# A change to a kernel

A Trainium2 kernel in raw Bass. Each change is traced through the code before it is run; then its result is given, and at the end why.

## The inputs

From the reference program:

~~~python
kernel_name = 'mk_gnn_ffn_d1_gnn_r32_fc9f8d'
~~~

The reference program's inputs, by name, type and shape:

~~~text
x: float32 [3125, 256]
src: int32 [53125]
dst: int32 [53125]
edge_attr3_3x1: float32 [53125, 3, 1]
edge_attr3_5x1: float32 [53125, 5, 1]
edge_attr_64: float32 [53125, 64]
edge_weight1: float32 [53125, 1]
L0_gnn_W_down: float32 [256, 64]
L0_gnn_b_down: float32 [64]
L0_gnn_W_up0: float32 [64, 128]
L0_gnn_b_up0: float32 [128]
L0_gnn_W_up1: float32 [64, 128]
L0_gnn_W_uph: float32 [64, 128]
L0_gnn_W_n1: float32 [384, 256]
L0_gnn_b_n1: float32 [256]
L0_gnn_ln_g: float32 [256]
L0_gnn_ln_b: float32 [256]
L0_gnn_W_n2: float32 [256, 256]
L0_gnn_b_n2: float32 [256]
L0_ffn_W1: float32 [256, 1024]
L0_ffn_b1: float32 [1024]
L0_ffn_Wg: float32 [1024, 8]
L0_ffn_bg: float32 [8]
L0_ffn_Wd: float32 [8, 1024, 256]
L0_ffn_bd: float32 [8, 256]
~~~

## The kernel

This version passes the check below. Parts that the changes do not touch are left out, as marked.

~~~python
import concourse.bass as bass
from concourse import mybir
from contextlib import ExitStack
F32 = mybir.dt.float32
BF16 = mybir.dt.bfloat16
I32 = mybir.dt.int32
ALU = mybir.AluOpType
ACT = mybir.ActivationFunctionType
AX = mybir.AxisListType
N, D, P, E = 3125, 256, 64, 53125
HID, NE = 1024, 8
S3, S5 = 3, 5
PLANES = 1 + S3 + S5
LN_EPS = 1e-5
L = 128
NT = -(-N // L)
# ... lines 17 to 23 stand in the diff
SLOTS = 3
CAP = SLOTS * L
STEP = 8
# ... lines 27 to 29 left out
TILES = CHUNKS * CHUNK
NSUB = TILES // STEP
E_PAD = TILES * L
REC = P + PLANES + 1
R_FAC, R_LOC = P, P + PLANES
ROWS = NB * CAP
BASE_MAX = (NT - 1) * L
MREC = 2 * D + 2
MSLOTS = (N - NE) // L + NE
MSURE = NT // 4 * 4
TAG = 4096
# ... lines 41 to 47 stand in the diff
XBATCH = -(-NT // STEP)
DEPTH = 8
def gnn_moe(nc, x, src, dst, dst_row, dst_at, sph_b, sph_a, rbf, fac, w_down, b_down, w_up0, b_up0, w_up1, w_uph,
            w_n1, b_n1, ln_g, ln_b, w_n2, b_n2, w1, b1, wg, bg, wd, bd, out):
    ctx = ExitStack()
    with ctx:
        def sb(name, shape, dt=F32):
            return ctx.enter_context(nc.sbuf_tensor(name, shape, dt))
        def sem(name):
            return ctx.enter_context(nc.semaphore(name))
        table = nc.dram_tensor("pair_table", [NT * L, P], F32, kind="Internal").ap()
        table3 = nc.dram_tensor("pair_table_parts", [NT * L, 3 * P], BF16, kind="Internal").ap()
        srt = nc.dram_tensor("sorted_edges", [ROWS, REC], F32, kind="Internal").ap()
# ... lines 61 to 64 left out
        arena = sb("arena", [L, 20920])
        work = sb("work", [L, WORK])
        at = 0
# ... lines 68 to 78 left out
        tab3 = early(3 * NT * P // 2).bitcast(BF16).rearrange("p (t j c) -> p t j c", j=3, c=P)
        rest = early(STEP * P).rearrange("p (t c) -> p t c", c=P)
        xn = [early(D).rearrange("p (k d) -> p k d", k=2) for _ in range(2)]
        dstw, ovr, capf = early(TILES), early(TILES), early(TILES)
        dup = dstw
        pairf, val, inv, posb = (early(TILES) for _ in range(4))
        shr = early(TILES).bitcast(I32)
        xst = early(NT * 6).rearrange("p (t s) -> p t s", s=6)
        zcols = ROWS * REC // L // ZREPS
# ... lines 88 to 95 stand in the diff
            at += 2 * SLOTS * REC
        oh6 = []
        for n in range(2):
            oh6.append(arena[:, at:at + 2 * SLOTS * W].rearrange("p (s w) -> p s w", w=W))
            at += 2 * SLOTS * W
        assert at <= 20920
        wd_sb = arena[:, 0:NE * HID // L * D]
        bd_sb = arena[:, NE * HID // L * D:(NE * HID // L + NE) * D]
        at = 0
        def take(n):
            nonlocal at
            at += n
            return work[:, at - n:at]
# ... lines 109 to 113 left out
        keyf = take(TILES)
# ... lines 115 to 118 left out
        prod = take(CHUNK * NKP).rearrange("p (t k) -> p t k", k=NKP)
        nbase, basef = take(NSUB), take(NSUB)
        basei = take(NSUB).bitcast(I32)
        posf = take(TILES)
        posi, cnt_i, cnt_s, rank_i = ([take(CHUNK).bitcast(I32) for _ in range(2)] for _ in range(4))
        rsum = [take(CHUNK) for _ in range(2)]
        assert at <= WORK
        none = sb("none", [1, NK])
        at = 0
# ... lines 128 to 134 stand in the diff
        ht = [take(D).rearrange("p (k n) -> p k n", k=2) for _ in range(2)]
        hx = [take(D).rearrange("p (k n) -> p k n", k=2) for _ in range(2)]
        hh = take(HID).rearrange("p (j n) -> p j n", j=HID // L)
        at_ohs = at
        assert at_ohs >= at_rec
        ohs = [take(2 * SLOTS * BW).rearrange("p (s k w) -> p s k w", k=PLANES, w=W) for _ in range(2)]
        lg = take(NT * NE).rearrange("p (t e) -> p t e", e=NE)
        assert at <= WORK
        at = at_ohs
# ... lines 144 to 146 left out
        at = 0
        le = take(NT * NE).rearrange("p (t e) -> p t e", e=NE)
        ohx, cum, sel = (take((NE + 1) * NT).rearrange("p (e t) -> p e t", t=NT) for _ in range(3))
        zer = take((NE + 1) * NT)
        kcm = take(MSLOTS * NE).rearrange("p (k e) -> p k e", e=NE)
        tix, eix, pad, mpos = (take(NT) for _ in range(4))
        cnt, slf, csl, off = (take(NE + 1) for _ in range(4))
        kex = take(MSLOTS)
        cni, kei, kused, mpi = (take(n).bitcast(I32) for n in (NE + 1, MSLOTS, MSLOTS, NT))
# ... lines 156 to 162 stand in the diff
            return arena[:, at - n:at]
        sp_rbf, sp_x, sp_pair = tail(P), tail(P), tail(P)
        sp_fac = tail(PLANES)
        sp_oh = tail(W)
# ... lines 167 to 173 stand in the diff
        lowb = sb("lowb", [L, L], BF16)
        uppb = sb("uppb", [L, L], BF16)
        keys = sb("keys", [L, NK], BF16)
        keysf = sb("keysf", [L, NB])
        iota_w = sb("iota_w", [L, W])
        wdn = sb("wdn", [L, 2, P])
        bdn_bc = sb("bdn_bc", [L, P])
        bdn_col = sb("bdn_col", [L, 1])
        wup = sb("wup", [L, 3, L])
        bup = sb("bup", [L, 1])
# ... lines 184 to 203 left out
        sp_eq = [sb(f"sp_eq{n}", [L, 1]) for n in range(2)]
# ... lines 205 to 208 left out
        nmr = sb("nmr", [L, NT])
        m1 = sb("m1", [L, NT])
        tok = sb("tok", [L, NT])
        e9 = sb("e9", [L, NE + 1])
        kio = sb("kio", [L, MSLOTS])
        oix = [sb(f"oix{n}", [L, 1], I32) for n in range(4)]
        ps = [ctx.enter_context(nc.psum_tensor(f"bank{n}", [L, 512], F32)) for n in range(8)]
        names = """turns ld_idx ld_edge ld_w0 ld_w ld_late zfill zfill_m zeros_set msets consts tbl_out v
# ... lines 217 to 223 stand in the diff
            sp_ld sp_ix sp_gx sp_v sp_in sp_ps sp_add agg_zero sp_a sp_b""".split()
        s = {n: sem(n) for n in names}
        ld_x = [sem(f"ld_x{n}") for n in range(XGRP + 1)]
# ... lines 227 to 230 left out
        ld_ring = [sem(f"ld_ring{n}") for n in range(RING)]
# ... lines 232 to 251 left out
        def stages(bucket, stage, loop):
            def step(n_, i, half):
                for q in range(4):
                    if n_ is None or 4 * n_ + q < PAIRS:
                        bucket(i, 4 * half + q)
                    for lag, run, over in stage[q]:
                        if n_ is None or 0 <= n_ - lag < NT + over:
                            run(2 * i + half - lag, (half - lag) % 2)
            for n_ in range(DEPTH // 2 * 2 + 2):
                step(n_, n_ // 2, n_ % 2)
            with loop(DEPTH // 2 + 1, (NT - 1) // 2) as i:
                step(None, i, 0)
                step(None, i, 1)
            for n_ in range((NT - 1) // 2 * 2, NT + DEPTH):
                step(n_, n_ // 2, n_ % 2)
# ... lines 267 to 284 left out
        def _(sp):
            sp.dma_start(srci[:, :], src).then_inc(s["ld_idx"], 16)
            sp.dma_start(dsti[:, :], dst).then_inc(s["ld_idx"], 16)
            sp.dma_start(basei[:, :], dst_at.broadcast_to([L, NSUB])).then_inc(s["ld_idx"], 16)
            for g in range(XGRP):
                t0, t1 = g * XGRP, min((g + 1) * XGRP, NT - 1)
                sp.dma_start(res[:, t0:t1, :], x[t0 * L:t1 * L, :].rearrange("(t p) d -> p t d", p=L)).then_inc(ld_x[g], 16)
            sp.wait_ge(s["msets"], 1)
            sp.dma_start(res[0:N_TAIL, NT - 1, :], x[N_FULL:N, :]).then_inc(ld_x[XGRP], 16)
            sp.dma_start(facs, fac).then_inc(s["ld_edge"], 16)
            sp.dma_start(sph3, sph_a).then_inc(s["ld_edge"], 16)
            sp.dma_start(sph5, sph_b).then_inc(s["ld_edge"], 16)
            def load_rows(i, par):
                c = 2 * i + par
                if not (isinstance(i, int) and i == 0):
                    sp.wait_ge(s["gx_read"], 2 * c - 2)
                sp.dma_start(rb[par].rearrange("p h t c -> p h (t c)"),
                             rbf.rearrange("(h p t) c -> p h (t c)", p=L, t=STEP)[:, bass.ds(2 * c, 2), :]).then_inc(ld_rb[par], 16)
            def load_near(i, n):
                h = 4 * i + n
                if not (isinstance(i, int) and i == 0):
                    sp.wait_ge(s["abs_v"], h - 3)
                sp.dma_start(near[n], dst_row[bass.ds(h, 1), :].broadcast_to([L, SUB])).then_inc(ld_near[n], 16)
            def load_window(i, n):
                h = 4 * i + n
                lo = sp.value_load(basei[0:1, bass.ds(h, 1)], min_val=0, max_val=BASE_MAX)
                if not (isinstance(i, int) and i == 0):
                    sp.wait_ge(s["gx_ps"], h - 3)
                sp.dma_start(xwin[n], table3[bass.ds(lo, L), :].rearrange("p (j c) -> p j c", j=3)).then_inc(ld_xw[n], 16)
# ... lines 314 to 317 left out
            sp.wait_ge(s["base_set"], 1)
            sp.wait_ge(s["tbl3_out"], 16)
            for n in range(4):
                load_window(0, n)
            with sp.Fori(1, CHUNKS // 2) as i:
                for par in range(2):
                    load_near(i, 2 * par)
                    load_near(i, 2 * par + 1)
                    load_window(i, 2 * par)
                    load_window(i, 2 * par + 1)
# ... lines 328 to 339 stand in the diff
                        sp.wait_ge(s["sp_v"], 2 * (h * STEP + t))
                    sp.dma_start(sp_rbf, rbf.rearrange("(h p t) c -> p h t c", p=L, t=STEP)[:, bass.ds(h, 1), t, :]
                                 .rearrange("p h c -> p (h c)")).then_inc(s["sp_ld"], 16)
                for t in range(STEP):
                    spill_rows(0, t)
                with sp.Fori(1, NSUB) as h:
                    for t in range(STEP):
                        spill_rows(h, t)
            choose(sp, lambda: buckets(sp, load_bucket), general)
            sp.wait_ge(s["nx_ready"], NT)
            sp.dma_start(bd_sb, bd.rearrange("(a e) d -> a (e d)", a=1).broadcast_to([L, NE * D])).then_inc(s["ld_late"], 16)
# ... lines 351 to 353 left out
            sp.wait_ge(s["tok_out"], 16 * NT)
            def load_tile(i, j):
                sp.wait_ge(s["my_sb"], i * 4 + j + 1)
                sp.dma_start(mr[j][:, :], msrt[bass.ds((i * 4 + j) * L, L), :]).then_inc(ld_mr[j], 16)
# ... lines 358 to 360 left out
            sp.wait_ge(s["moe_rdy"], 1)
# ... lines 362 to 365 left out
        def _(gp):
            gp.iota(keysf[:, :], pattern=[[1, NB]], base=0, channel_multiplier=0, allow_small_or_imprecise_dtypes=True).then_inc(s["consts"], 1)
            gp.iota(iota_w[:, :], pattern=[[1, W]], base=0, channel_multiplier=0, allow_small_or_imprecise_dtypes=True).then_inc(s["consts"], 1)
# ... lines 369 to 393 left out
            def spill_gather(c):
                wait_apart(gp, s["sp_ix"], c + 1)
                gp.indirect_dma_start(out=sp_x, out_offset=None, in_=table[:, :],
                                      in_offset=bass.IndirectOffsetOnAxis(ap=sp_idx[:, 0:1], axis=0)).then_inc(s["sp_gx"], 16)
            def roots(n):
                with gp.Fori(0, n) as i:
                    wait_apart(gp, s["ln_m"], 2 * i + 2)
                    gp.tensor_scalar(v2[:, :], mv2[:, :, 1], LN_EPS, None, ALU.add).then_inc(s["ln_e"], 1)
                    wait_apart(gp, s["ln_e"], i + 1)
                    gp.tensor_tensor(r2[:, :], v2[:, :], minus_half[:, :], ALU.pow).then_inc(s["ln_r"], 1)
# ... lines 404 to 431 left out
        def _(act):
# ... lines 433 to 439 left out
            for h in range(2):
                for k, m in enumerate((w_up0, w_up1, w_uph)):
                    loads.append((wup[h * P:(h + 1) * P, k, :], m))
            for o, a in early_loads:
                act.dma_start(o, a).then_inc(s["ld_w0"], 16)
            act.wait_ge(s["zeros_set"], 1)
            for g in range(XGRP + 1):
# ... lines 447 to 453 stand in the diff
                act.wait_ge(s["xn_read"], t + 1)
                act.activation(xnt[:, t, :, :], ps[1 + t % 2][:, 0:D].rearrange("p (k n) -> p k n", k=2), ACT.Copy).then_inc(s["xt_sb"], 1)
# ... lines 456 to 458 left out
            def picks(i, n):
                h = 4 * i + n
                act.wait_ge(ld_near[n], 16 * i + 16)
                if not (isinstance(i, int) and i == 0 and n < 2):
                    act.wait_ge(s["pick_v"], h - 1)
                act.activation(away[n % 2], near[n], ACT.Abs, bias=nbase[:, bass.ds(h, 1)]).then_inc(s["abs_v"], 1)
# ... lines 465 to 467 left out
                act.activation(pick[n].rearrange("p t e -> p (t e)"), away[n % 2], ACT.Relu, bias=1.0, scale=-1.0).then_inc(s["pick_v"], 1)
            def turned_xt(g):
                t0, t1 = g * STEP, min((g + 1) * STEP, NT)
                act.wait_ge(s["pt_ps"], g + 1)
                act.activation(xT[:, 4 * t0:4 * t1, :], ps[3 + g % 2][:, 0:(t1 - t0) * 4 * W].rearrange("p (q w) -> p q w", w=W),
                               ACT.Identity, bias=bdn_col[:, :]).then_inc(s["pt_sb"], 1)
# ... lines 474 to 494 left out
            with act.Fori(1, CHUNKS // 2) as i:
# ... lines 496 to 500 left out
            def take_sums(i, j):
                if j % 2 == 0:
                    return
# ... lines 504 to 519 stand in the diff
                act.activation(hs[par], u[par], ACT.Silu).then_inc(s["sil_out"], 1)
            def turned_h(t, par):
                act.wait_ge(s["th_ps"], t + 1 + 2)
                act.activation(ht[par], ps[5][:, 0:D].rearrange("p (k n) -> p k n", k=2), ACT.Copy).then_inc(s["th_sb"], 1)
            def turned_x(t, par):
                act.wait_ge(s["tx_ps"], t + 1 + 2)
                act.activation(hx[par], ps[5][:, 0:D].rearrange("p (k n) -> p k n", k=2), ACT.Copy).then_inc(s["tx_sb"], 1)
            def gathered(t, par):
                act.wait_ge(s["g4_ps"], t + 1 + 1)
                act.activation(g4[:, :], ps[5][:, D:D + L], ACT.Copy).then_inc(s["g4_sb"], 1)
            def gelus(bank, out_, lo):
                for m in range(HALF):
                    done = act.activation(out_[:, lo + m, :], ps[bank][:, m * L:(m + 1) * L], ACT.Gelu, bias=b1c[:, lo + m:lo + m + 1])
                return done
            def gelu(h):
                def run(t, par):
                    act.wait_ge(s["h_ps"], 2 * t + h + 1)
                    act.wait_ge(s["g4_ps"], t + 1)
# ... lines 538 to 549 stand in the diff
                          zeros_m[:, :].unsqueeze(1).broadcast_to([L, 2 * (MSLOTS + 1), MREC // 2])).then_inc(s["zfill_m"], 16)
            choose(act, fused, general)
            act.wait_ge(s["ex_in"], 1)
# ... lines 553 to 556 left out
            def gelu_m(t, par):
                act.wait_ge(s["mh_ps"], t + 1)
                act.wait_ge(s["my_ps"], t + 1)
# ... lines 560 to 566 left out
            where = last_tiles(act)
            for k in range(MSURE - 2, MSLOTS):
                where(k, lambda: gelu_m(k, k % 2))
# ... lines 570 to 576 stand in the diff
                for k in range(2):
                    done = nc.tensor.transpose(ps[par][:, k * L:(k + 1) * L], src_[:, k * L:(k + 1) * L], ident[:, :])
                return done
# ... lines 580 to 600 left out
            def proj_t(g):
                t0, t1 = g * STEP, min((g + 1) * STEP, NT)
                if g >= 2:
                    pe.wait_ge(s["pt_sb"], g - 1)
# ... lines 605 to 611 stand in the diff
            pe.wait_ge(s["base_ready"], 1)
            nc.tensor.matmul(rank, onesf[0:1, :], none[:, :], start=True, stop=True)
            def count(m, par, k):
# ... lines 615 to 654 left out
            def sums(i, j):
                o, b = j % 2, i * RING + j
                pe.wait_ge(ld_ring[j], 16 * i + 16)
                pe.wait_ge(s["ohs_ready"], b + 1 + 2)
                if j % 2 == 0:
                    pe.wait_ge(s["agg_sb"], i * (RING // 2) + j // 2 + 1)
                for c in range(SLOTS):
                    for h in range(2):
                        done = nc.tensor.matmul(ps[0][h * P:(h + 1) * P, o * BW:(o + 1) * BW], ring[j][:, h, c, 0:P],
# ... lines 664 to 689 stand in the diff
                pe.wait_ge(s["y_read"], t + 1)
                if alone:
                    pe.wait_ge(s["g_read"], t + 3)
                for k in range(2):
                    done = nc.tensor.matmul(ps[4][:, 0:D], ht[par][:, k, :], wn2[:, k, :], start=(k == 0), stop=(k == 1))
                done.then_inc(s["y_ps"], 1)
            def hidden(out_, a, lo):
                for m in range(HALF):
                    for k in range(2):
                        done = nc.tensor.matmul(out_[:, m * L:(m + 1) * L], w1_sb[:, k, (lo + m) * L:(lo + m + 1) * L],
                                                a[:, k, :], start=(k == 0), stop=(k == 1))
                return done
            def turn_x(t, par, alone=0):
                pe.wait_ge(s["xf_ready"], t + 1)
                pe.wait_ge(s["th_sb"], (min(t + 2, NT) if isinstance(t, int) else t + 2 - alone) + 1)
                if not alone and not (isinstance(t, int) and t < 2):
                    pe.wait_ge(s["g4_sb"], t)
                turn(xf[par], 5).then_inc(s["tx_ps"], 1)
            def lift(h):
                def run(t, par):
                    pe.wait_ge(s["tx_sb"], t + 1 + 2)
                    pe.wait_ge(s["h_sb"], 2 * t + h + 1)
                    hidden(ps[6 + h], hx[par], h * HALF).then_inc(s["h_ps"], 1)
                return run
# ... lines 714 to 720 stand in the diff
                    done = nc.tensor.matmul(ps[5][g:g + L // 4, D:D + L], wgs[:, m, :], hh[:, m, :], start=(m < 4), stop=(m >= 4))
                done.then_inc(s["g4_ps"], 1)
            def logits(t, par, alone=0):
                pe.wait_ge(s["g4_sb"], t + 1 + 1)
                pe.wait_ge(s["y_read"], (min(t + 3, NT) if isinstance(t, int) else t + 3 - 2 * alone) + 1)
# ... lines 726 to 733 stand in the diff
                for h in range(2):
                    done = nc.tensor.matmul(ps[0][h * P:(h + 1) * P, 0:BW], sp_pair, sp_ohs[h].rearrange("p k w -> p (k w)"), start=True, stop=True)
                done.then_inc(s["sp_ps"], 1)
            def general():
                pe.wait_ge(s["pt_sb"], XBATCH)
                with pe.Fori(0, TILES) as c:
# ... lines 740 to 748 stand in the diff
                    lift(0)(t, par)
                    lift(1)(t, par)
                    gate(t, par, alone=1)
                    logits(t, par, alone=1)
# ... lines 753 to 771 left out
            def expert(i, j):
# ... lines 773 to 779 left out
                done.then_inc(s["my_ps"], 1)
# ... lines 781 to 795 left out
        def _(dve):
# ... lines 797 to 814 left out
            dve.tensor_scalar(uppb[:, :], lowf[:, :], -1.0, 1.0, ALU.mult, ALU.add).then_inc(s["base_ready"], 1)
# ... lines 816 to 820 left out
            dve.tensor_scalar(dsti, srci, W - 1, None, ALU.bitwise_and).then_inc(v, 1)
# ... lines 822 to 824 left out
            dve.tensor_scalar(srci, srci, W.bit_length() - 1, None, ALU.logical_shift_right).then_inc(v, 1)
            dve.wait_ge(v, own())
            dve.tensor_copy(locf, dsti)
            dve.tensor_copy(keyf, srci).then_inc(v, 1)
# ... lines 829 to 835 left out
            dve.tensor_scalar(inv, shr, 1.0 / HIGH - 1.0, 1.0, ALU.mult, ALU.add).then_inc(v, 1)
# ... lines 837 to 841 left out
            for d in range(1, STEP):
                dve.tensor_tensor(rows3[2][:, :, d:], rows3[0][:, :, d:], rows3[0][:, :, 0:STEP - d], ALU.is_equal).then_inc(v, 1)
                dve.wait_ge(v, own())
                dve.tensor_tensor(rows3[1][:, :, d:], rows3[1][:, :, d:], rows3[2][:, :, d:], ALU.add).then_inc(v, 1)
                dve.wait_ge(v, own())
            dve.wait_ge(s["msets"], 2)
            def guess(y, v_, var, sm, base):
                dve.tensor_scalar(v_, var, LN_EPS, None, ALU.add).then_inc(sm, 1)
# ... lines 850 to 852 left out
                dve.tensor_scalar(y.bitcast(I32), y.bitcast(I32), -1.0, RSQRT, ALU.mult, ALU.add).then_inc(sm, 1)
                dve.wait_ge(sm, base + 3)
            def rsqrt(y, v_, a, var, sm, base):
                guess(y, v_, var, sm, base)
                for n_ in range(3):
# ... lines 858 to 861 left out
                    dve.scalar_tensor_tensor(y, a, 1.5, y, ALU.add, ALU.mult).then_inc(sm, 1)
# ... lines 863 to 878 left out
            def take_tab(g):
                t0, t1 = g * STEP, min((g + 1) * STEP, NT)
                dve.wait_ge(s["pr_ps"], t1)
                dve.tensor_tensor(tab[:, t0:t1, :], ps[3 + g % 2][:, 0:(t1 - t0) * P].rearrange("p (t c) -> p t c", c=P),
                                  bdn_bc[:, :].unsqueeze(1).broadcast_to([L, t1 - t0, P]), ALU.add).then_inc(s["tab_v"], 1)
                dve.wait_ge(s["tab_v"], 4 * g + 1)
                dve.tensor_copy(tab3[:, t0:t1, 0, :], tab[:, t0:t1, :]).then_inc(s["tab_v"], 1)
                dve.wait_ge(s["tab_v"], 4 * g + 2)
                dve.tensor_tensor(rest[:, 0:t1 - t0, :], tab[:, t0:t1, :], tab3[:, t0:t1, 0, :], ALU.subtract).then_inc(s["tab_v"], 1)
                dve.wait_ge(s["tab_v"], 4 * g + 3)
                dve.tensor_copy(tab3[:, t0:t1, 1, :], rest[:, 0:t1 - t0, :]).then_inc(s["tab_v"], 1)
                dve.wait_ge(s["tab_v"], 4 * g + 4)
                dve.tensor_tensor(tab3[:, t0:t1, 2, :], rest[:, 0:t1 - t0, :], tab3[:, t0:t1, 1, :], ALU.subtract).then_inc(s["tab_sb"], 1)
# ... lines 892 to 924 left out
            def edge_rows(i, par):
# ... lines 926 to 941 left out
                dve.tensor_tensor(posf[:, cols], rank_i[par], posb[:, cols], ALU.add).then_inc(s["rank_v"], 1)
# ... lines 943 to 945 left out
                dve.scalar_tensor_tensor(posi[par], ovr[:, cols], float(1 << 20), posf[:, cols], ALU.mult, ALU.add).then_inc(s["pos_ready"], 1)
# ... lines 947 to 953 left out
            def add_x(t):
                row = res[:, bass.ds(t, 1), :].rearrange("p a d -> p (a d)")
                dve.tensor_scalar(row, row, r1[:, bass.ds(t, 1)], nmr[:, bass.ds(t, 1)], ALU.mult, ALU.add).then_inc(s["x_up"], 1)
# ... lines 957 to 983 left out
            dve.tensor_reduce(flaw[:, 2:3], dstw, AX.X, ALU.min).then_inc(v, 1)
# ... lines 985 to 988 left out
            dve.tensor_reduce(mxo[:, :], flaw[:, 0:3], AX.X, ALU.max).then_inc(s["sum_in"], 1)
            dve.wait_ge(s["ld_w"], 16 * 17)
            dve.wait_ge(s["x_up"], NT)
            dve.tensor_tensor(res[:, :, :], res[:, :, :], bn2[:, :].unsqueeze(1).broadcast_to([L, NT, D]), ALU.add)
            dve.wait_ge(s["sum_ps"], 1)
# ... lines 994 to 1000 stand in the diff
                dve.wait_ge(ld_ring[j], 16 * i + 16)
                slots = ring[j].rearrange("p m s r -> p (m s) r")
                dve.tensor_tensor(oh6[o], slots[:, :, R_LOC:R_LOC + 1].broadcast_to([L, 2 * SLOTS, W]),
                                  iota_w[:, :].unsqueeze(1).broadcast_to([L, 2 * SLOTS, W]), ALU.is_equal).then_inc(s["oh_w"], 1)
                dve.wait_ge(s["oh_w"], b + 1)
                dve.wait_ge(s["agg_ps"], b + 1 + RING - 2)
                dve.tensor_tensor(ohs[o], oh6[o].unsqueeze(2).broadcast_to([L, 2 * SLOTS, PLANES, W]),
                                  slots[:, :, R_FAC:R_FAC + PLANES].unsqueeze(3).broadcast_to([L, 2 * SLOTS, PLANES, W]),
                                  ALU.mult).then_inc(s["ohs_ready"], 1)
            def next_hot(i, j):
                if not isinstance(i, int) or i * RING + j + 1 < PAIRS:
                    hot(i + (j + 1) // RING, (j + 1) % RING)
            def pairx(t, par, general=False):
# ... lines 1014 to 1029 stand in the diff
                    t, par = h
                    dve.wait_ge(s["n1_ps"], t + 1 + 2)
                    dve.wait_ge(s["sil_out"], t + 1)
                    dve.tensor_tensor(u[par], ps[3][:, 0:D], bn1[:, :], ALU.add).then_inc(s["n1_read"], 1)
                if g:
                    take_g(*g)
                if f:
                    t, par = f
                    row = res[:, bass.ds(t, 1), :].rearrange("p a d -> p (a d)")
                    dve.wait_ge(s["y_ps"], t + 1)
                    dve.tensor_tensor(row, row, ps[4][:, 0:D], ALU.add).then_inc(s["y_read"], 1)
                if h:
                    t, par = h
                    dve.wait_ge(s["n1_read"], t + 1 + 1)
                    dve.bn_stats(st[0][:, :], u[par]).then_inc(sm, 1)
                if f:
                    t, par = f
                    wait_apart(dve, s["y_read"], t + 1 + 1)
                    dve.bn_stats(st[1][:, :], row).then_inc(sm, 1)
# ... lines 1049 to 1051 left out
                if h:
                    dve.bn_aggr(mv2[:, 0, :], st[0][:, :]).then_inc(s["ln_m"], 1)
                if f:
                    dve.bn_aggr(mv2[:, 1, :], st[1][:, :]).then_inc(s["ln_m"], 1)
                if not (h and f):
                    dve.sem_inc(s["ln_m"], 1)
                dve.wait_ge(s["ln_m"], 2 * n_ + 2)
# ... lines 1059 to 1063 left out
            def rows_out(n_, h, f):
                wait_apart(dve, s["ln_v"], 3 * n_ + 3)
                dve.wait_ge(s["ln_r"], n_ + 1)
                if h:
                    t, par = h
                    dve.scalar_tensor_tensor(u[par], u[par], r2[:, 0:1], bet[:, :], ALU.mult, ALU.add).then_inc(s["sil_in"], 1)
                if f:
                    t, par = f
                    row = res[:, bass.ds(t, 1), :].rearrange("p a d -> p (a d)")
                    dve.wait_ge(s["tx_ps"], t + 1)
                    dve.tensor_scalar(xf[par], row, mv2[:, 1, 0:1], r2[:, 1:2], ALU.subtract, ALU.mult).then_inc(s["xf_ready"], 1)
                    dve.tensor_scalar(hid[:, bass.ds(t, 1), :].rearrange("p a d -> p (a d)"), row, mv2[:, 1, 0:1], r2[:, 1:2],
                                      ALU.subtract, ALU.mult).then_inc(s["hid_v"], 1)
                    dve.wait_ge(s["hid_v"], t + 1)
                if h:
                    dve.wait_ge(s["sil_in"], h[0] + 1)
            def there(t, par):
                return (t, par) if not isinstance(t, int) or 0 <= t < NT else None
            def norm_in(t, par):
                if not isinstance(t, int) or t < NT + 2:
# ... lines 1084 to 1086 left out
            def norm_out(t, par):
                rows_out(t, there(t, par), there(t - 2, par))
            def take_g(t, par):
# ... lines 1090 to 1096 stand in the diff
                dve.tensor_scalar(sp_idx[:, :], col(dstf), 1.0, None, ALU.mult).then_inc(s["sp_ix"], 1)
                dve.tensor_scalar(sp_fac[:, 0:1], col(facs), 1.0, None, ALU.mult)
                dve.tensor_scalar(sp_fac[:, 1:1 + S3], sph3[:, bass.ds(c, 1), :].rearrange("p a s -> p (a s)"), col(facs), None, ALU.mult)
                dve.tensor_scalar(sp_fac[:, 1 + S3:PLANES], sph5[:, bass.ds(c, 1), :].rearrange("p a s -> p (a s)"), col(facs), None, ALU.mult)
                dve.tensor_scalar(sp_oh, iota_w[:, :], col(locf), None, ALU.is_equal).then_inc(s["sp_v"], 1)
                dve.wait_ge(s["sp_v"], 2 * c + 1)
                dve.wait_ge(s["sp_ld"], 16 * c + 16)
# ... lines 1104 to 1113 stand in the diff
                        done = dve.tensor_scalar(sp_key[h], sp_oh, sp_eq[h][:, :], None, ALU.mult)
                    done.then_inc(s["sp_b"], 1)
                    dve.wait_ge(s["sp_b"], n_ + 1)
                    for h in range(2):
                        done = dve.tensor_tensor(sp_ohs[h], sp_key[h].unsqueeze(1).broadcast_to([L, PLANES, W]),
# ... lines 1119 to 1127 stand in the diff
                with dve.Fori(0, TILES) as c:
# ... lines 1129 to 1136 stand in the diff
                    take_g(t, par)
                tiles(dve, NT, tile)
            def fast():
# ... lines 1140 to 1142 left out
            dve.wait_ge(s["g_read"], NT + 3)
# ... lines 1144 to 1147 left out
            dve.tensor_reduce(m1[:, :], lg[:, :, :], AX.X, ALU.max).then_inc(v, 1)
# ... lines 1149 to 1153 left out
            dve.scalar_tensor_tensor(lg[:, :, :], lg[:, :, :], -float(NE), e9[:, 0:NE].unsqueeze(1).broadcast_to([L, NT, NE]),
                                     ALU.mult, ALU.add).then_inc(v, 1)
            dve.wait_ge(v, own())
            dve.tensor_reduce(eix[:, :], lg[:, :, :], AX.X, ALU.min).then_inc(v, 1)
            dve.wait_ge(v, own())
            dve.tensor_scalar(eix[:, :], eix[:, :], float(NE), None, ALU.add).then_inc(v, 1)
            dve.tensor_scalar(pad[:, :], tok[:, :], float(N), None, ALU.is_ge).then_inc(v, 1)
            own()
            dve.wait_ge(v, own())
            dve.tensor_scalar(tix[:, :], eix[:, :], -1.0, float(NE), ALU.mult, ALU.add).then_inc(v, 1)
# ... lines 1164 to 1166 left out
            dve.tensor_tensor(eix[:, :], eix[:, :], tix[:, :], ALU.add).then_inc(v, 1)
            dve.wait_ge(v, own())
            keys3 = [L, NE + 1, NT]
            dve.tensor_tensor(ohx[:, :, :], eix[:, :].unsqueeze(1).broadcast_to(keys3), e9[:, :].unsqueeze(2).broadcast_to(keys3),
                              ALU.is_equal).then_inc(s["ohx_ready"], 1)
            dve.tensor_scalar(recs[:, :, 2 * D + 1], tok[:, :], -1.0, float(TAG), ALU.mult, ALU.add)
            dve.wait_ge(s["ex_out"], 1)
            dve.tensor_reduce(m1[:, :], le[:, :, :], AX.X, ALU.add).then_inc(v, 1)
# ... lines 1175 to 1179 left out
            dve.tensor_tensor_scan(flat, ps[7][:, 0:cells], zer[:, :], 0.0, ALU.add, ALU.add).then_inc(v, 1)
# ... lines 1181 to 1189 left out
            dve.tensor_scalar(cni[:, :], cnt[:, :], float(L - 1), None, ALU.add).then_inc(v, 1)
# ... lines 1191 to 1195 left out
            dve.tensor_tensor_scan(csl[:, :], slf[:, :], zer[:, 0:NE + 1], 0.0, ALU.add, ALU.add).then_inc(v, 1)
# ... lines 1197 to 1203 left out
            dve.tensor_tensor(cum[:, :, :], cum[:, :, :], ps[6][:, 0:cells].rearrange("p (e t) -> p e t", t=NT), ALU.add).then_inc(v, 1)
            dve.wait_ge(v, own())
            dve.tensor_tensor(cum[:, :, :], cum[:, :, :], off[:, :].unsqueeze(2).broadcast_to(keys3), ALU.add).then_inc(v, 1)
# ... lines 1207 to 1209 left out
            dve.tensor_reduce(mpos[:, :], sel[:, :, :].rearrange("p e t -> p t e"), AX.X, ALU.add).then_inc(v, 1)
# ... lines 1211 to 1216 left out
            dve.tensor_reduce(kex[:, :], kcm[:, :, :], AX.X, ALU.add).then_inc(v, 1)
# ... lines 1218 to 1220 left out
            def finish(i, j, first=False):
# ... lines 1222 to 1227 left out
                dve.wait_ge(s["my_ps"], t + 1 + 2)
                dve.tensor_tensor(yo[par], ps[6 + par][:, 0:D], bd_sb[:, bass.ds(ex * D, D)], ALU.add).then_inc(s["my_v"], 1)
                dve.wait_ge(s["my_v"], t + 1)
                dve.scalar_tensor_tensor(yo[par], yo[par], mr[j][:, 2 * D:2 * D + 1], mr[j][:, D:2 * D],
                                         ALU.mult, ALU.add).then_inc(s["my_sb"], 1)
# ... lines 1233 to 1278 left out
~~~

## The check

Each version is built for the chip and then run in the instruction-level simulator with its race detector on. The run must end, and the outputs must be finite and agree with the reference within bounds. A version can fail by a data race, a semaphore race, a deadlock, NaN or inf, wrong values, a read of memory that it has not written, or a refusal by the build. The simulator fills memory that was never written with NaN and refuses most reads of bytes that still belong to an earlier tile.

## Change 1, to the kernel above

~~~diff
--- before.py
+++ after.py
@@ -17,7 +17,7 @@
 N_FULL = N // L * L
 N_TAIL = N - N_FULL
 W = 16
-NB = -(-N // (2 * W)) * 2
+NB = NT * (L // W)
 PAIRS = NB // 2
 NK, NKP = PAIRS + 1, PAIRS + 2
 HIGH = 1 << 12
@@ -41,7 +41,7 @@
 HALF = HID // L // 2
 RING = 8
 RSQRT = float(0x5f3759df)
-ZREPS = 84
+ZREPS = 80
 WORK = 10632
 BW = PLANES * W
 XGRP = 5
@@ -88,8 +88,8 @@
         assert at + zcols <= 20920
         zeros = arena[:, 20920 - zcols:20920]
         xnt = hid.rearrange("p t (k n) -> p t k n", k=2)
-        agg = arena[:, 0:(PAIRS + 2) * BW].rearrange("p (q s w) -> p q s w", s=PLANES, w=W)
-        at = (PAIRS + 2) * BW
+        agg = arena[:, 0:PAIRS * BW].rearrange("p (q s w) -> p q s w", s=PLANES, w=W)
+        at = PAIRS * BW
         ring = []
         for n in range(RING):
             ring.append(arena[:, at:at + 2 * SLOTS * REC].rearrange("p (m s r) -> p m s r", m=2, r=REC))
@@ -128,7 +128,7 @@
         nx = [take(4 * BW) for _ in range(2)]
         sq = [take(2 * 8 * 4 * W).rearrange("p (h s n) -> p h s n", h=2, s=8) for _ in range(2)]
         at_node = at
-        node = [take(3 * L).rearrange("p (k q h w) -> p k q h w", k=3, q=4, h=2) for _ in range(2)]
+        node = [take(3 * L).rearrange("p (k n) -> p k n", k=3) for _ in range(2)]
         u = [take(D) for _ in range(2)]
         xf = [take(D) for _ in range(2)]
         hs = [take(D) for _ in range(2)]
@@ -156,7 +156,7 @@
         assert at <= at_node
         hh2 = [hh, work[:, at:at + HID].rearrange("p (j n) -> p j n", j=HID // L)]
         assert at + HID <= at_node
-        at = (PAIRS + 2) * BW
+        at = PAIRS * BW
         def tail(n):
             nonlocal at
             at += n
@@ -167,7 +167,7 @@
         sp_key = [tail(W) for _ in range(2)]
         sp_ohs = [tail(BW).rearrange("p (k w) -> p k w", w=W) for _ in range(2)]
         zeros_m = sb("zeros_m", [L, MREC // 2])
-        xT = sb("xT", [L, PAIRS + 2, W])
+        xT = sb("xT", [L, PAIRS, W])
         ident = sb("ident", [L, L])
         onesf = sb("onesf", [L, L])
         lowf = sb("lowf", [L, L])
@@ -217,7 +217,7 @@
             xn_ready xn_read xt_sb pr_ps tab_v tab_sb tbl3_out x_up pt_ps pt_sb
             oh_ready rank_done rank_read base_ready base_set abs_v pick_v gx_ps gx_read flds_v flds_a place_v rank_v pos_ready sum_in sum_ps spill_set
             oh_w ohs_ready agg_ps agg_sb
-            nx_ready up_ps up_sb red_sb n1_ps n1_read ln_m ln_e ln_r ln_v hid_v sil_in sil_out th_ps th_sb y_ps y_read
+            nx_ready up_ps left_sb up_sb red_sb n1_ps n1_read ln_m ln_e ln_r ln_v hid_v sil_in sil_out th_ps th_sb y_ps y_read
             xf_ready tx_ps tx_sb h_ps h_sb g4_ps g4_sb g_ps g_read
             ex_in ex_out ohx_ready rk_ps tok_rdy moe_rdy tok_out
             mt_ps mt_sb mh_ps mh_sb my_ps my_v my_sb
@@ -328,12 +328,12 @@
                     load_rows(i, par)
             for par in range(2):
                 sp.wait_ge(scat[par], CHUNK * 16 * (CHUNKS // 2))
-            by_pair = srt.rearrange("(b m p s) r -> b p m s r", b=PAIRS, m=2, s=SLOTS)
+            by_pair = srt.rearrange("(t m q p s) r -> t q p m s r", t=NT, m=2, q=4, s=SLOTS)
             def load_bucket(i, j):
                 b = i * RING + j
                 if not (isinstance(i, int) and i == 0):
                     sp.wait_ge(s["agg_ps"], b + 1)
-                sp.dma_start(ring[j], by_pair[bass.ds(b, 1), :, :, :, :].rearrange("b p m s r -> (b p) m s r")).then_inc(ld_ring[j], 16)
+                sp.dma_start(ring[j], by_pair[bass.ds(2 * i + j // 4, 1), j % 4, :, :, :, :].rearrange("t p m s r -> (t p) m s r")).then_inc(ld_ring[j], 16)
             def general():
                 def spill_rows(h, t):
                     if not (isinstance(h, int) and h == 0 and t == 0):
@@ -447,7 +447,7 @@
                 act.wait_ge(ld_x[g], 16)
             act.dma_start(srt.rearrange("(p a) r -> p (a r)", p=L).rearrange("p (n c) -> p n c", c=zcols),
                           zeros.unsqueeze(1).broadcast_to([L, ZREPS, zcols])).then_inc(s["zfill"], 16)
-            for n_, k in (("agg_sb", 1), ("up_sb", 2), ("sil_out", 2), ("th_sb", 1), ("tx_sb", 2), ("g4_sb", 1),
+            for n_, k in (("agg_sb", 1), ("up_sb", 1), ("sil_out", 2), ("th_sb", 1), ("tx_sb", 2), ("g4_sb", 1),
                           ("h_sb", 2), ("mt_sb", 2), ("mh_sb", 2)):
                 act.sem_inc(s[n_], k)
             for t in range(NT):
@@ -504,16 +504,16 @@
                 act.wait_ge(s["agg_ps"], i * RING + j + 1 + RING)
                 act.activation(agg[:, bass.ds(i * RING + j - 1, 2), :, :].rearrange("p q s w -> p (q s w)"),
                                ps[0][:, 0:2 * BW], ACT.Copy).then_inc(s["agg_sb"], 1)
-            def squares(h):
-                def run(t, par):
-                    act.wait_ge(s["up_ps"], 2 * t + h + 1 + 4)
-                    act.wait_ge(s["n1_ps"], t + 1)
-                    act.activation(node[par][:, 0, :, h, :], ps[1][:, 0:4 * W].rearrange("p (q w) -> p q w", q=4),
-                                   ACT.Identity, bias=bup[:, :])
-                    act.activation(sq[par][:, h, 0:S3, :], ps[1][:, 4 * W:4 * W * (1 + S3)].rearrange("p (s n) -> p s n", s=S3), ACT.Square)
-                    act.activation(sq[par][:, h, S3:S3 + S5, :], ps[2][:, 0:4 * W * S5].rearrange("p (s n) -> p s n", s=S5),
-                                   ACT.Square).then_inc(s["up_sb"], 1)
-                return run
+            def squares(t, par):
+                act.wait_ge(s["up_ps"], t + 1 + 2)
+                act.wait_ge(s["n1_ps"], t + 1)
+                both = [ps[n][:, 0:512].rearrange("p (h n) -> p h n", h=2) for n in (1, 2)]
+                act.activation(sq[par][:, :, PLANES - 2, :], ps[3][:, D:D + 2 * 4 * W].rearrange("p (h n) -> p h n", h=2),
+                               ACT.Square).then_inc(s["left_sb"], 1)
+                act.activation(node[par][:, 0, :].rearrange("p (h n) -> p h n", h=2), both[0][:, :, 0:4 * W], ACT.Identity, bias=bup[:, :])
+                act.activation(sq[par][:, :, 0:S3, :].rearrange("p h s n -> p h (s n)"), both[0][:, :, 4 * W:], ACT.Square)
+                act.activation(sq[par][:, :, S3:PLANES - 2, :].rearrange("p h s n -> p h (s n)"), both[1],
+                               ACT.Square).then_inc(s["up_sb"], 1)
             def silu(t, par):
                 act.wait_ge(s["sil_in"], t + 1)
                 act.wait_ge(s["th_ps"], t + 1)
@@ -538,12 +538,12 @@
                     gelus(6 + h, hh, h * HALF).then_inc(s["h_sb"], 1)
                 return run
             def fused():
-                stages(take_sums, (((2, squares(0), 0),), ((4, turned_h, 0), (7, gathered, 0), (6, gelu(0), 0)), ((2, squares(1), 0),),
+                stages(take_sums, (((2, squares, 0),), ((7, gathered, 0), (4, turned_h, 0), (6, gelu(0), 0)), (),
                                    ((3, silu, 0), (6, gelu(1), 0), (5, turned_x, 0))), act.Fori)
             def general():
                 act.wait_ge(s["sp_add"], TILES * PAIRS)
                 def tile(t, par):
-                    for run in (squares(0), squares(1), silu, turned_h, turned_x, gelu(0), gelu(1), gathered):
+                    for run in (squares, silu, turned_h, turned_x, gelu(0), gelu(1), gathered):
                         run(t, par)
                 tiles(act, NT, tile)
             act.dma_start(msrt.rearrange("(p a) r -> p (a r)", p=L).rearrange("p (n c) -> p n c", c=MREC // 2),
@@ -570,7 +570,7 @@
                 where(k + 1, lambda: turned_m(k + 1, (k + 1) % 2))
         @block.tensor
         def _(pe):
-            for n_, k in (("agg_ps", RING), ("up_ps", 4), ("n1_ps", 2), ("th_ps", 2), ("tx_ps", 2), ("g4_ps", 1), ("my_ps", 2)):
+            for n_, k in (("agg_ps", RING), ("up_ps", 2), ("n1_ps", 2), ("th_ps", 2), ("tx_ps", 2), ("g4_ps", 1), ("my_ps", 2)):
                 pe.sem_inc(s[n_], k)
             pe.wait_ge(s["consts"], 10)
             def turn(src_, par):
@@ -605,7 +605,7 @@
                 for h in range(2):
                     for k in range(2):
                         done = nc.tensor.matmul(ps[3 + g % 2][h * P:(h + 1) * P, 0:(t1 - t0) * 4 * W], wdn[:, k, :],
-                                                xnt[:, t0:t1, k, :].rearrange("p t (q h w) -> p h t q w", q=4, h=2)[:, h, :, :, :],
+                                                xnt[:, t0:t1, k, :].rearrange("p t (h n) -> p h t n", h=2)[:, h, :, :],
                                                 start=(k == 0), stop=(k == 1))
                 done.then_inc(s["pt_ps"], 1)
             rank = ps[0][:, 0:NK]
@@ -664,26 +664,31 @@
                                                 ohs[o][:, h * SLOTS + c, :, :].rearrange("p k w -> p (k w)"),
                                                 start=(c == 0), stop=(c == SLOTS - 1))
                 done.then_inc(s["agg_ps"], 1)
-            def up(h):
-                def run(t, par):
-                    pe.wait_ge(s["nx_ready"], t + 1)
-                    pe.wait_ge(s["up_sb"], 2 * t + h + 2)
-                    rows = slice(h * P, (h + 1) * P)
-                    for bank, lo, k, a, n_ in ((1, 0, 0, 0, 1), (1, 1, 1, 1, S3), (2, 0, 2, 1 + S3, S5)):
-                        done = nc.tensor.matmul(ps[bank][:, 4 * W * lo:4 * W * (lo + n_)], wup[rows, k, :],
+            def up(t, par, alone=0):
+                pe.wait_ge(s["nx_ready"], t + 1)
+                pe.wait_ge(s["up_sb"], t + 1)
+                if alone or not (isinstance(t, int) and t == 0):
+                    pe.wait_ge(s["n1_read"], t + alone)
+                for bank, at_, k, a, n_ in ((3, D, 2, PLANES - 1, 1), (1, 0, 0, 0, 1), (1, 4 * W, 1, 1, S3), (2, 0, 2, 1 + S3, S5 - 1)):
+                    for h in range(2):
+                        lo = at_ + h * (4 * W if bank == 3 else 4 * 4 * W)
+                        rows = slice(h * P, (h + 1) * P)
+                        done = nc.tensor.matmul(ps[bank][:, lo:lo + 4 * W * n_], wup[rows, k, :],
                                                 nx[par][rows, 4 * W * a:4 * W * (a + n_)], start=True, stop=True)
-                    done.then_inc(s["up_ps"], 1)
-                return run
-            def n1(t, par):
-                pe.wait_ge(s["red_sb"], 2 * t + 2)
+                done.then_inc(s["up_ps"], 1)
+            def n1(t, par, alone=0):
+                pe.wait_ge(s["red_sb"], t + 1)
                 pe.wait_ge(s["n1_read"], t + 1)
+                pe.wait_ge(s["left_sb"], min(t + 2, NT) if isinstance(t, int) else t + 2 - alone)
                 for k in range(3):
-                    done = nc.tensor.matmul(ps[3][:, 0:D], node[par][:, k, :, :, :].rearrange("p q h w -> p (q h w)"),
+                    done = nc.tensor.matmul(ps[3][:, 0:D], node[par][:, k, :],
                                             wn1[:, k, :], start=(k == 0), stop=(k == 2))
                 done.then_inc(s["n1_ps"], 1)
             def turn_h(t, par, alone=0):
                 pe.wait_ge(s["sil_out"], t + 1 + 2)
                 pe.wait_ge(s["tx_sb"], t + 1 + alone)
+                if not alone and not (isinstance(t, int) and t < 3):
+                    pe.wait_ge(s["g4_sb"], t - 1)
                 turn(hs[par], 5).then_inc(s["th_ps"], 1)
             def n2(t, par, alone=0):
                 pe.wait_ge(s["th_sb"], t + 1 + 1)
@@ -714,7 +719,7 @@
             def gate(t, par, alone=0):
                 pe.wait_ge(s["h_sb"], 2 * t + 2 + 2)
                 pe.wait_ge(s["tx_sb"], (min(t + 2, NT) if isinstance(t, int) else t + 2 - alone) + 2)
-                pe.wait_ge(s["th_sb"], (min(t + 4, NT) if isinstance(t, int) else t + 4 - 3 * alone) + 1)
+                pe.wait_ge(s["th_sb"], (min(t + 3, NT) if isinstance(t, int) else t + 3 - 2 * alone) + 1)
                 pe.wait_ge(s["g4_sb"], t + 1)
                 for m in range(HID // L):
                     g = m % 4 * (L // 4)
@@ -726,8 +731,8 @@
                 pe.wait_ge(s["g_read"], t + 3)
                 nc.tensor.matmul(ps[4][:, D:D + NE], g4[:, :], fours[:, :], start=True, stop=True).then_inc(s["g_ps"], 1)
             def fused():
-                stages(sums, (((2, up(0), 0),), ((3, n1, 0), (4, turn_h, 0), (7, gate, 0), (6, lift(0), 0)),
-                              ((2, up(1), 0), (4, n2, 0), (7, logits, 0)), ((6, lift(1), 0), (5, turn_x, 0))), pe.Fori)
+                stages(sums, (((2, up, 0),), ((3, n1, 0), (7, gate, 0), (6, lift(0), 0), (4, turn_h, 0)),
+                              ((4, n2, 0), (7, logits, 0)), ((6, lift(1), 0), (5, turn_x, 0))), pe.Fori)
             def spill_sums(c, q):
                 n_ = c * PAIRS + q
                 pe.wait_ge(s["sp_in"], n_ + 1)
@@ -740,9 +745,8 @@
                     with pe.Fori(0, PAIRS) as q:
                         spill_sums(c, q)
                 def tile(t, par):
-                    up(0)(t, par)
-                    up(1)(t, par)
-                    n1(t, par)
+                    up(t, par, alone=1)
+                    n1(t, par, alone=1)
                     turn_h(t, par, alone=1)
                     n2(t, par, alone=1)
                     turn_x(t, par, alone=1)
@@ -994,7 +998,6 @@
             dve.tensor_scalar(spill[:, :], ps[7][0:1, 0:1], 0.0, None, ALU.is_gt).then_inc(s["spill_set"], 1)
             for par in range(2):
                 dve.wait_ge(scat[par], CHUNK * 16 * (CHUNKS // 2))
-            dve.memset(agg[:, PAIRS:PAIRS + 2, :, :], 0.0)
             def hot(i, j):
                 o, b = j % 2, i * RING + j
                 dve.wait_ge(s["ohs_ready"], b + 1)
@@ -1014,16 +1017,15 @@
                 if not general:
                     last = 2 * t + 2
                     dve.wait_ge(s["agg_sb"], (min(last, PAIRS // 2) if isinstance(t, int) else last) + 1)
-                dve.wait_ge(s["up_ps"], 2 * t + 2)
+                dve.wait_ge(s["up_ps"], t + 1)
                 dve.tensor_tensor(nx[par].rearrange("p (s q w) -> p q s w", s=PLANES, q=4), agg[:, bass.ds(4 * t, 4), :, :],
                                   xT[:, bass.ds(4 * t, 4), :].unsqueeze(2).broadcast_to([L, 4, PLANES, W]), ALU.mult).then_inc(s["nx_ready"], 1)
-            def norms(h):
-                def run(t, par):
-                    dve.wait_ge(s["up_sb"], 2 * t + h + 1 + 2)
-                    for k, a, n_ in ((1, 0, S3), (2, S3, S5)):
-                        done = dve.tensor_reduce(node[par][:, k, :, h, :], sq[par][:, h, a:a + n_, :].rearrange("p s (q w) -> p q w s", q=4), AX.X, ALU.add)
-                    done.then_inc(s["red_sb"], 1)
-                return run
+            def norms(t, par):
+                dve.wait_ge(s["up_sb"], t + 1 + 1)
+                for k, a, n_ in ((1, 0, S3), (2, S3, S5)):
+                    done = dve.tensor_reduce(node[par][:, k, :].rearrange("p (h n) -> p h n", h=2),
+                                             sq[par][:, :, a:a + n_, :].rearrange("p h s n -> p h n s"), AX.X, ALU.add)
+                done.then_inc(s["red_sb"], 1)
             def rows_in(n_, h, f, g=None):
                 sm, k = s["ln_v"], 3 * n_
                 if h:
@@ -1090,7 +1092,7 @@
                 dve.wait_ge(s["g_ps"], t + 1)
                 dve.tensor_tensor(lg[:, bass.ds(t, 1), :], ps[4][:, D:D + NE].unsqueeze(1), bgr[:, :].unsqueeze(1), ALU.add).then_inc(s["g_read"], 1)
             def fused():
-                stages(next_hot, (((1, pairx, 0),), ((2, norms(0), 0),), ((3, norm_in, 5),), ((3, norm_out, 2), (2, norms(1), 0))), dve.Fori)
+                stages(next_hot, (((1, pairx, 0),), (), ((3, norm_in, 5),), ((3, norm_out, 2), (2, norms, 0))), dve.Fori)
             def spill_tile(c):
                 def col(a):
                     return a[:, bass.ds(c, 1)]
@@ -1104,10 +1106,10 @@
                 dve.wait_ge(s["sp_gx"], 16 * c + 16)
                 dve.tensor_tensor(sp_pair, sp_x, sp_rbf, ALU.mult).then_inc(s["sp_v"], 1)
                 wait_apart(dve, s["sp_v"], 2 * c + 2)
-                with dve.Fori(0, PAIRS) as q:
-                    n_ = c * PAIRS + q
+                def spill_pair(t, q):
+                    n_ = c * PAIRS + 4 * t + q
                     for h in range(2):
-                        done = dve.tensor_tensor(sp_eq[h][:, :], col(keyf), keysf[:, bass.ds(2 * q + h, 1)], ALU.is_equal)
+                        done = dve.tensor_tensor(sp_eq[h][:, :], col(keyf), keysf[:, bass.ds(8 * t + 4 * h + q, 1)], ALU.is_equal)
                     done.then_inc(s["sp_a"], 1)
                     dve.wait_ge(s["sp_a"], n_ + 1)
                     for h in range(2):
@@ -1119,9 +1121,12 @@
                                                  sp_fac.unsqueeze(2).broadcast_to([L, PLANES, W]), ALU.mult)
                     done.then_inc(s["sp_in"], 1)
                     dve.wait_ge(s["sp_ps"], n_ + 1)
-                    row = agg[:, bass.ds(q, 1), :, :].rearrange("p q s w -> p (q s w)")
+                    row = agg[:, bass.ds(4 * t + q, 1), :, :].rearrange("p q s w -> p (q s w)")
                     dve.tensor_tensor(row, row, ps[0][:, 0:BW], ALU.add).then_inc(s["sp_add"], 1)
                     dve.wait_ge(s["sp_add"], n_ + 1)
+                with dve.Fori(0, NT) as t:
+                    for q in range(4):
+                        spill_pair(t, q)
             def general():
                 dve.memset(agg[:, 0:PAIRS, :, :], 0.0).then_inc(s["agg_zero"], 1)
                 dve.wait_ge(s["agg_zero"], 1)
@@ -1129,8 +1134,7 @@
                     spill_tile(c)
                 def tile(t, par):
                     pairx(t, par, general=True)
-                    for run in (norms(0), norms(1)):
-                        run(t, par)
+                    norms(t, par)
                     for n_, h, f in ((2 * t, (t, par), None), (2 * t + 1, None, (t, par))):
                         rows_in(n_, h, f)
                         rows_out(n_, h, f)
~~~

### Trace

1. The diff, hunk by hunk.
- NB becomes `NT * (L // W)`: NT=25, so NB goes 196→200, PAIRS 98→100, NK 99→101, ROWS 75264→76800.
- `ZREPS` 84→80.
- `agg`, the ring start, the `tail` start and `xT` drop their `+ 2`.
- `node` is flattened to (k n).
- `left_sb` is a new semaphore.
- `by_pair` pairs buckets 8t+q and 8t+4+q.
- Initial counts: `up_sb` 2→1, `up_ps` 4→2.
- `squares`, `up` and `norms` each handle both halves; one plane goes to bank 3, columns 256–383.
- Stage order changes on ACT, PE and DVE; `turn_h` gains a `g4_sb` wait; `gate` waits for one `th_sb` fewer.
- `proj_t` uses (h n).
- The `agg` pad memset goes.
- The spill loop becomes t by q.

2. Sizes. The pad of two pairs is now real: 100·144 = 14400 columns, equal to (98+2)·144. The ring adds 8·444 = 3552 and `oh6` 192, giving 18144 of 20920. `zcols` = 76800·74/128/80 = 555 exactly, so the fill covers all rows. `prod` grows by 32 columns and `zeros` by 37. Their layouts have omitted lines, so those totals cannot be formed. The main-phase layout sums to 9480 through `lg`, below 10632.

3. Does each pair still meet its own nodes? Row order (t m q p s) makes the bucket 8t+4m+q. `load_bucket` with b=8i+j takes t=2i+j//4 and q=j%4: b=0 is t0 q0, b=45 (i=5, j=5) is t=11 q=1, b=99 (i=12, j=3) is t=24 q=3. `sums` sends m=h to partitions h·64. In `proj_t` the column is 64h+16q+w, so `xT[:, 4t+q, w]` on half h is the same node. The spill key `8 * t + 4 * h + q` agrees. `node` column 64h+16q+w is then the natural row for `n1`. The mapping is consistent.

4. Is all of `agg` written without the memset? `stages` issues buckets for n=0..9, the loop i=5..11 (n=10..23), and n=24 (b=96..99). `take_sums` stores pairs at every odd j, the last being 98 and 99. `turned_xt` reaches `xT` row 4·25=100. `pairx(24)` waits for min(50,50)+1=51 on `agg_sb`, which starts at 1 and gains 50. All is written first.

5. Shapes in `up`. Bank 1 holds, per half, 64 columns for plane 0 and 192 for planes 1–3. Bank 2 holds 256 per half, `nx` columns 256–511. Bank 3 holds 64 per half, `nx` 512–575. `squares` puts these in `sq` planes 0–2, 3–6 and 7; `norms` reduces 0–2 and 3–7. The Square/Identity reads are PSUM to SBUF fp32, legal. Repeated `start=True` in a bank clears bits, not data (the Trainium skill's PSUM page), and each column group is one matmul.

6. Bank 3 now has two uses. Can PE write it while DVE reads `ps[3][:, 0:D]`? `n1_read` must start at 1, because `rows_in` waits t+2 after its own increment. `up(t)` waits `n1_read` ≥ t, which is the read of tile t-2. PE order is up(t), n1(t-1), up(t+1), so t-2 is the latest `n1` issued: covered. `n1(t)` waits `left_sb` ≥ min(t+2, 25), meaning `squares(t+1)` has emptied the left columns, and up(t+1) is the latest writer. For t=0 the value is 2; for t=12 it is 14; for t=24 it is 25, the final count. DVE's read and ACT's left read alternate through these two waits.

7. Do the initial counts fit? `up(t)` needs `up_sb` ≥ t+1 = 1 + squares through t-1. `squares(t)` needs `up_ps` ≥ t+3 = 2 + up through t. `pairx(t)` needs `up_ps` ≥ t+1, so up(t-2) has read that `nx`. `norms(t)` needs `up_sb` ≥ t+2. `squares(t)` needs `n1_ps` ≥ t+1, hence n1(t-2), which itself waited on norms(t-2); both `sq[par]` and `node[par]` are free.

8. Is there a cycle at step n? `n1(n-3)` needs squares(n-2), first on ACT in that step, and norms(n-3), DVE step n-1. squares(n-2) needs up(n-2), issued earlier on PE, and n1(n-4). up(n-2) needs pairx(n-2) at DVE step n-1 and the n1 read of n-4, also step n-1. `sums(4n+1)` ahead of n1 uses the one-hot made at DVE q0. None loops back. In step 3, n1(0) needs squares(1), whose up(1) is issued just before.

9. Bank 5 after reordering: gate(n-7), turn_h(n-4), turn_x(n-5). gate needs turned_h(n-5) (`th_sb` t+4) and turned_x(n-6) (`tx_sb` t+4), both from step n-1. turn_h needs `g4_sb` ≥ t-1, gathered(t-3)=gathered(n-7); ACT now runs `gathered` before `turned_h`, so no deadlock. turn_x needs turned_h(n-4) and gathered(n-7). At the tail, gate(24) asks 26 of `th_sb`, total 1+25. turn_h(3) asks 2, supplied by gathered(0) in step 7.

10. General path: `up` waits t+1 and `n1` waits `left_sb` t+1 for a register t. An integer t=24 gives 25 too. `tiles` is left out; `turn_x` already has the same form of count. The spill total is 416·100 on both sides.

11. Can two matmuls collide? Inside `for h in range(2)`, K=64 operands at partitions 0 and 64 write one bank back to back; formerly `up_sb` stood between up(0) and up(1). The Trainium skill's PSUM page says writes from different row tiles into one bank × quadrant may overlap and raise `PSUM_COLLISION`. No wait separates them. They write disjoint columns on one engine, and the TensorE page says MATMULs start and complete in program order. So values are unaffected in an ordered execution, but the chip hazard is real; whether the check reports it is not shown.

12. Weighing. Mapping, shapes, counts and buffer reuse close. The riskiest new sharing across engines is bank 3, closed by `n1_read` and `left_sb`. The only open fault is the row-tile overlap in `up`, a data race if the detector models concurrency inside TensorE; bytes are disjoint and issue is in order, so a pass is the likelier forecast.

Verdict before the run: it passes the check (chance of passing: 64 in 100).

### Result

The version failed with a data race.

~~~text
PsumBankConflict: PSUM bank conflict (core 0): PE WRITE(bank3) and the earlier PE WRITE(bank3) both use PSUM bank 3, partitions 0-31, and nothing orders them: the earlier instruction is PE instruction #2253 and engine PE is only synchronized with PE instructions through #2246. PSUM collision: two Tensor Engine matmuls from different row tiles (stationary operands at SBUF partitions 0 and 64, tiling mode 64x128) write the same PSUM bank quadrant (partitions 0-127 and 0-127) without ordering. The PE array runs different row tiles of one tiling mode concurrently; on trn2 this is NRT error 1004 (PSUM_COLLISION) at 4 or more fp32 columns per matmul and silently wrong sums at 1-2 columns.
Prior Instruction I-3245 :  PE Matmult wait:S[up_sb]>=1 out=[dt.float32@bank3_set+256:[[512, 128], [1, 64]]] in=[dt.float32@work_set+512:[[10632, 64], [1, 64]], dt.float32@wup_set+256:[[384, 64], [1, 128]]] start_tensor_calc=True stop_tensor_calc=True tile_size=(64, 128) tile_position=(0, 0) 
Current Instruction I-3246 :  PE Matmult out=[dt.float32@bank3_set+320:[[512, 128], [1, 64]]] in=[dt.float32@work_set+680960:[[10632, 64], [1, 64]], dt.float32@wup_set+24832:[[384, 64], [1, 128]]] start_tensor_calc=True stop_tensor_calc=True tile_size=(64, 128) tile_position=(64, 0) 
~~~

## Trying a fix

Step 11 of the trace already found this fault. In `up`, I-3245 reads partition 0 and writes `bank3_set+256`, then I-3246 reads partition 64 and writes `bank3_set+320` with no wait. Banks 1 and 2 repeat it. The repair must complete one row tile before the other starts.

~~~diff
--- before.py
+++ after.py
@@ -218,5 +218,5 @@
             oh_ready rank_done rank_read base_ready base_set abs_v pick_v gx_ps gx_read flds_v flds_a place_v rank_v pos_ready sum_in sum_ps spill_set
             oh_w ohs_ready agg_ps agg_sb
-            nx_ready up_ps left_sb up_sb red_sb n1_ps n1_read ln_m ln_e ln_r ln_v hid_v sil_in sil_out th_ps th_sb y_ps y_read
+            nx_ready up_lo up_ps left_sb up_sb red_sb n1_ps n1_read ln_m ln_e ln_r ln_v hid_v sil_in sil_out th_ps th_sb y_ps y_read
             xf_ready tx_ps tx_sb h_ps h_sb g4_ps g4_sb g_ps g_read
             ex_in ex_out ohx_ready rk_ps tok_rdy moe_rdy tok_out
@@ -670,8 +670,11 @@
                 if alone or not (isinstance(t, int) and t == 0):
                     pe.wait_ge(s["n1_read"], t + alone)
-                for bank, at_, k, a, n_ in ((3, D, 2, PLANES - 1, 1), (1, 0, 0, 0, 1), (1, 4 * W, 1, 1, S3), (2, 0, 2, 1 + S3, S5 - 1)):
-                    for h in range(2):
+                for h in range(2):
+                    rows = slice(h * P, (h + 1) * P)
+                    if h == 1:
+                        done.then_inc(s["up_lo"], 1)
+                        pe.wait_ge(s["up_lo"], t + 1)
+                    for bank, at_, k, a, n_ in ((3, D, 2, PLANES - 1, 1), (1, 0, 0, 0, 1), (1, 4 * W, 1, 1, S3), (2, 0, 2, 1 + S3, S5 - 1)):
                         lo = at_ + h * (4 * W if bank == 3 else 4 * 4 * W)
-                        rows = slice(h * P, (h + 1) * P)
                         done = nc.tensor.matmul(ps[bank][:, lo:lo + 4 * W * n_], wup[rows, k, :],
                                                 nx[par][rows, 4 * W * a:4 * W * (a + n_)], start=True, stop=True)
~~~

All four matmuls of half 0 are issued first, and the last raises `up_lo`; matmuls complete in order, so the wait for `t + 1` covers banks 1, 2 and 3 before half 1 writes. Half 1 of one tile is ordered before the next tile by `up_ps` and `up_sb`. The count starts at zero and rises once per tile on either path. The remaining risk is a second fault in bank 5, since the run stopped at the first tile. Chance of passing: 86 in 100.

The patched version passed the check.

The run confirms that with `up_lo` in place the whole kernel passes, banks 1 and 2 included; it was not run on a chip. This is a cure: both row tiles still write the same banks, now one after the other. It gives up all overlap between the halves, even where their banks differ. "The repair must complete one row tile before the other starts" is too strong: halves in different banks need no such wait. No printed line shows another place to mend.

## Why change 1 failed

Two TensorE writes from different row tiles of one tiling mode into one bank × quadrant need ordering. The message states it, and the Trainium skill's PSUM page agrees: error 1004 at 4 or more columns, guarded by bank × quadrant, not by address. Each matmul here writes 64, 192 or 256 columns, so a chip would be harmed too. Before the change, `up(1)` waited for `up_sb` to count `squares(0)` of the same tile.

The trace in hindsight. Step 11 went wrong in its conclusion. It found the exact pair, named the collision and the lost `up_sb` wait, then set them aside: "They write disjoint columns on one engine" and "values are unaffected in an ordered execution".

Two things were assumed. First, that starting and completing in program order excludes overlap; the Trainium skill's TensorE page has row tiles running concurrently, about 4 ns apart. Second, that disjoint columns help; the rule goes by bank × quadrant, and software has to synchronise different row tiles.

"whether the check reports it is not shown" was fair: the check names a race detector, but not what it models inside TensorE. The inner `for h in range(2):` under one `bank` showed the hazard on the chip fully, as no wait stands between the two values of h.

Step 12 then called this fault "open", yet gave "bytes are disjoint and issue is in order" as grounds for forecasting a pass; neither orders two row tiles. The counts of steps 6 to 9 hold, and the patched version passed with them unchanged.

To carry over. When a change leaves no wait between matmuls from different row tiles of one tiling mode, such as K=64 operands at partitions 0 and 64, check that they share no PSUM bank × quadrant; where they share one, a wait or an explicit drain must separate them. Disjoint columns and in-order completion do not suffice.
